# Causal feature-map attention and gated integer-weight feed-forward with two layer norms

A Trainium2 kernel in raw Bass, and a series of changes to it. Each change is traced through the code, then its result is given.

The kernel walks eight batches; each has 24 attention steps over four (query half, head group) chunks, and one list, `PLAN`, gives every engine its order of work. The tensor engine writes scores into the two `slot` PSUM tensors, the scalar engine turns them into `probs` (three slots) with `Exp`, gpsimd masks the diagonal blocks, and `weigh` sums context and denominator into `ctx_ps` and `den_ps`, with part of the denominator first added up in `acc` on the vector engine. Projections, transposes and the feed-forward matmuls are threaded between the steps and take turns on the `misc` banks, which in the ending also include the four `slot` banks. Features go through DRAM to fill `key_stack` and `query_stack`, and normalised rows in `x1` become the fp16 pair `x1T_hi` and `x1T_lo`. All order between engines comes from counting semaphores whose targets are worked out from batch and step numbers and from positions in `PLAN`.

## The inputs

The reference program's inputs, by name, type and shape:

~~~text
L0_attn_x: float32 [8, 1024, 256]
L0_attn_Wp: float32 [256, 40]
L0_attn_bp: float32 [40]
L0_attn_Wv: float32 [256, 256]
L0_attn_Wo: float32 [256, 256]
L0_ffn_w_gate: int32 [768, 256]
L0_ffn_w_up: int32 [768, 256]
L0_ffn_w_down: int32 [256, 768]
~~~

## The kernel

This version passes the check below.

~~~python
from contextlib import ExitStack
import concourse.bass as bass
from concourse import mybir
P = 128
ALU = mybir.AluOpType
ACT = mybir.ActivationFunctionType
AX = mybir.AxisListType
F32 = mybir.dt.float32
F16 = mybir.dt.float16
BF16 = mybir.dt.bfloat16
I32 = mybir.dt.int32
RMAX = bass.bass_isa.ReduceOp.max
DEPTH = 5
NF = 2 ** DEPTH
QUANT = 1.0 / 127.0
EPS = 1e-5
CH = 512
P_SLOTS = 3
HSLOTS = 3
LAG = 2
def seq_postln_kernel(nc, x, xT, Wp, bp, Wv, Wo, wgT, wuT, wdT, out):
    B, T, D = x.shape
    H = Wp.shape[1] // DEPTH
    DH = D // H
    F = wgT.shape[1]
    NT = T // P
    KD = D // P
    NG = H // 4
    NC = T // CH
    TC = CH // P
    M1 = F // P
    HD = H * DEPTH
    HT = NT // 2
    VZ = D + HD
    assert DH == 32 and NF == 32 and KD == 2 and NG == 2 and NC == 2 and M1 == 6 and NT == 8
    CHUNKS = [(c, g) for c in range(NC) for g in range(NG)]
    STEPS = [(q, c, g, j) for q, (c, g) in enumerate(CHUNKS) for j in range(TC * (c + 1))]
    NS = len(STEPS)
    NQ = len(CHUNKS)
    DIAG = [i for i, (q, c, g, j) in enumerate(STEPS) if j >= TC * c]
    ADD_FROM = {2: 3, 3: 1}
    ADDED = [i for i, (q, c, g, j) in enumerate(STEPS) if q in ADD_FROM and j >= ADD_FROM[q]]
    ADDS = [i for i in ADDED if STEPS[i][3] > ADD_FROM[STEPS[i][0]]]
    NA = len(ADD_FROM)
    LAST = {q: max(i for i, s in enumerate(STEPS) if s[0] == q) for q in range(NQ)}
    GROUP_END = {g: max(i for i, s in enumerate(STEPS) if s[2] == g) + 1 for g in range(NG)}
    GATES = NC * M1
    STACK_DMAS = 4 * 2
    def gate_pair(d, n):
        return [("gate", d, n), ("tanh", d, n), ("up", d, n), ("hidden", d, n)]
    def halves(d, n):
        return [("hid_hi", d, n), ("hid_lo", d, n)]
    def turn_x1(d, c):
        return [(kind, d, c, k) for k in range(KD) for kind in ("turn_x1", "split_x1")]
    def turn_f(d, g, c):
        return [("turn_f", d, g, c), ("phi", d, g, c)]
    def vz(d, *tiles):
        return [(kind, d, t) for t in tiles for kind in ("vz", "vz_out")]
    def project(d, c):
        return [(kind, d, c, s) for s in range(2) for kind in ("project", "residual")]
    def down(d, c, s):
        return [("down", d, c, s), ("ffn_residual", d, c, s)]
    def norm(ln, d, c):
        return [("stats", ln, d, c), ("rsqrt", ln, d, c)]
    BETWEEN = {
        0: [("stack", 0, 1)] + down(-1, 0, 0),
        1: down(-1, 0, 1) + norm(1, -1, 0),
        2: vz(1, 0, 1, 2) + [("apply", 1, -1, 0), ("store", -1, 0)],
        3: project(-1, 1) + norm(0, -1, 1),
        4: vz(1, 3, 4, 5) + [("load_x", 0), ("apply", 0, -1, 1), ("bias", 1, 0), ("squash", 1, 0)],
        5: vz(1, 6, 7) + [("features", 1, 0)],
        6: turn_x1(-1, 1) + [("load_xT", 2), ("bias", 1, 1), ("squash", 1, 1), ("features", 1, 1)],
        7: gate_pair(-1, 6),
        8: gate_pair(-1, 7) + halves(-1, 6),
        9: gate_pair(-1, 8) + halves(-1, 7),
        10: gate_pair(-1, 9) + halves(-1, 8),
        11: project(0, 0) + halves(-1, 9) + norm(0, 0, 0),
        12: gate_pair(-1, 10) + [("apply", 0, 0, 0)],
        13: gate_pair(-1, 11) + halves(-1, 10),
        14: turn_x1(0, 0) + halves(-1, 11),
        15: turn_f(1, 0, 0) + down(-1, 1, 0),
        16: turn_f(1, 0, 1) + down(-1, 1, 1) + norm(1, -1, 1) + [("phi_store", 1, 0)],
        17: gate_pair(0, 0),
        18: [("stack", 1, 0)] + gate_pair(0, 1) + halves(0, 0) + [("apply", 1, -1, 1), ("store", -1, 1)],
        19: gate_pair(0, 2) + halves(0, 1),
        20: gate_pair(0, 3) + halves(0, 2),
        21: gate_pair(0, 4) + halves(0, 3),
        22: gate_pair(0, 5) + halves(0, 4),
        23: halves(0, 5) + turn_f(1, 1, 0) + turn_f(1, 1, 1) + [("phi_store", 1, 1)],
    }
    BATCH_AT = {"stats": 2, "rsqrt": 2, "apply": 2}
    LAST_BETWEEN = {
        17: gate_pair(0, 0),
        18: halves(0, 0) + [("apply", 1, -1, 1), ("store", -1, 1)],
        19: gate_pair(0, 1),
        20: halves(0, 1),
        21: [], 22: [], 23: [],
    }
    def ending():
        b = B - 1
        return ([("sum", b, NS - 1), ("weigh", b, NS - 3)] + gate_pair(b, 2) + [("weigh", b, NS - 2), ("weigh", b, NS - 1)] + halves(b, 2)
                + [("normalise", b, NQ - 1)] + gate_pair(b, 3) + halves(b, 3) + gate_pair(b, 4) + halves(b, 4)
                + project(b, 1) + norm(0, b, 1) + gate_pair(b, 5) + halves(b, 5) + [("apply", 0, b, 1)]
                + down(b, 0, 0) + turn_x1(b, 1) + down(b, 0, 1)
                + gate_pair(b, 6) + gate_pair(b, 7) + halves(b, 6) + gate_pair(b, 8) + halves(b, 7)
                + gate_pair(b, 9) + halves(b, 8) + gate_pair(b, 10) + halves(b, 9) + gate_pair(b, 11) + halves(b, 10)
                + halves(b, 11) + norm(1, b, 0) + [("apply", 1, b, 0), ("store", b, 0)]
                + [step for s in range(2) for step in down(b, 1, s)
                   + [("stats_half", b, 1, s), ("apply_half", b, 1, s), ("store_half", b, 1, s)]])
    def between(b, i):
        found = []
        for what, *n in (LAST_BETWEEN if b == B - 1 and i in LAST_BETWEEN else BETWEEN)[i]:
            at = BATCH_AT.get(what, 1) - 1
            n[at] += b
            if 0 <= n[at] < B and (what not in ("load_x", "load_xT") or n[at] > 0):
                found += [(what, *n)]
        return found
    def first_projections():
        plan = [("scale",)]
        for h in range(2):
            plan += vz(0, *range(HT * h, HT * (h + 1))) + [("bias", 0, h), ("squash", 0, h), ("features", 0, h)]
        for c in range(NC):
            for g in range(NG):
                plan += turn_f(0, g, c)
        plan += [("phi_store", 0, 0), ("stack", 0, 0), ("phi_store", 0, 1), ("load_xT", 1)]
        return plan
    def attention(s):
        b, i = divmod(s, NS)
        plan = []
        if b < B:
            plan += [("scores", b, i), ("exps", b, i)]
            if i in DIAG:
                plan += [("mask", b, i)]
            if s == 0:
                plan += [("weights",)]
        if s >= 1 and (s - 1) % NS in ADDS and s <= B * NS:
            plan += [("sum", *divmod(s - 1, NS))]
        plan += between(b, i)
        if LAG <= s < B * NS - 1:
            b, i = divmod(s - LAG, NS)
            plan += [("weigh", b, i)] + [("normalise", b, q) for q in range(NQ) if LAST[q] == i]
        return plan
    PLAN = first_projections()
    for s in range(B * NS):
        PLAN += attention(s)
    ENDING = len(PLAN)
    PLAN += ending()
    FIRST_GATE = min(n for n, e in enumerate(PLAN) if e[0] == "gate")
    MISC, misc_uses, turn = {}, [0] * 6, 0
    for at, (what, *n) in enumerate(PLAN):
        if what in ("scale", "vz", "turn_f", "project", "turn_x1", "gate", "up", "down"):
            k = turn % (2 if at < ENDING else 6)
            MISC[(what, *n)] = (k, misc_uses[k])
            misc_uses[k] += 1
            turn += 1
    TURNS = {tuple(n): at for at, n in enumerate([n for what, *n in PLAN if what == "turn_f"])}
    NORM = {tuple(n): at for at, n in enumerate([n for what, *n in PLAN if what == "stats"])}
    with ExitStack() as ctx:
        def sb(name, shape, dt):
            return ctx.enter_context(nc.sbuf_tensor(name, shape, dt))
        def sem(name):
            return ctx.enter_context(nc.semaphore(name))
        xT_sb = sb("xT_sb", [P, KD, T], F32)
        x_sb = sb("x_sb", [P, NT, D], F32)
        vz_sb = sb("vz_sb", [P, 2, NT, VZ], F32)
        z_sb = sb("z_sb", [P, NT, HD], F32)
        u_sb = sb("u_sb", [P, NT * H, DEPTH], F32)
        feat = sb("feat", [P, NT * H, NF], F32)
        phi_hi = sb("phi_hi", [P, NG, T], F16)
        phi_lo = sb("phi_lo", [P, NG, T], F16)
        key_stack = sb("key_stack", [P, H, T], F16)
        query_stack = sb("query_stack", [P, H, T], F16)
        probs = sb("probs", [P, P_SLOTS, 4, CH], F32)
        ctxT = sb("ctxT", [P, NG, CH], F32)
        ctx_raw = sb("ctx_raw", [P, CH], F32)
        den_turned = sb("den_turned", [P, CH // 32, 32], F32)
        den_recip = sb("den_recip", [P, CH // 32, 1], F32)
        den_inv = sb("den_inv", [P, CH], F32)
        acc = sb("acc", [P, 4, CH], F32)
        x1 = sb("x1", [P, NT, D], F32)
        x1T_hi = sb("x1T_hi", [P, KD, T], F16)
        x1T_lo = sb("x1T_lo", [P, KD, T], F16)
        WN = KD * F
        HB = M1 * CH // 2
        work = sb("work", [P, 2 * HB + (2 + 2 + HSLOTS) * CH], F32)
        hid_hi = work[:, 0:HB].bitcast(F16).rearrange("p (m n) -> p m n", m=M1)
        hid_lo = work[:, HB:2 * HB].bitcast(F16).rearrange("p (m n) -> p m n", m=M1)
        tanh_g = work[:, 2 * HB:2 * HB + 2 * CH].rearrange("p (s n) -> p s n", s=2)
        gated = work[:, 2 * HB + 2 * CH:2 * HB + 4 * CH].rearrange("p (s n) -> p s n", s=2)
        hid = work[:, 2 * HB + 4 * CH:2 * HB + (4 + HSLOTS) * CH].rearrange("p (s n) -> p s n", s=HSLOTS)
        w_int = [work[:, n * WN:(n + 1) * WN].bitcast(I32) for n in range(3)]
        w_rest = work[:, 3 * WN:4 * WN]
        wvp_sb = sb("wvp_sb", [P, KD, VZ], F32)
        bp_sb = sb("bp_sb", [P, HD], F32)
        wo_sb = sb("wo_sb", [P, KD, D], F32)
        w_parts = sb("w_parts", [P, 3, 3, WN], BF16)
        ident = sb("ident", [P, P], F32)
        ones = sb("ones", [P, 32], F32)
        scale_row = sb("scale_row", [1, P], F32)
        feat_scale = sb("feat_scale", [P, 1], F32)
        neg_half = sb("neg_half", [P, TC], F32)
        bn = sb("bn", [P, TC, 6], F32)
        mv = sb("mv", [P, TC, 2], F32)
        var_eps = sb("var_eps", [P, TC], F32)
        rstd = sb("rstd", [P, TC], F32)
        w_max = sb("w_max", [P, 4], F32)
        w_gmax = sb("w_gmax", [P, 4], F32)
        rest_max = sb("rest_max", [P, 3], F32)
        w_one = sb("w_one", [P, 2], F32)
        w_prod = sb("w_prod", [P, 1], F32)
        w_inv = sb("w_inv", [P, 1], F32)
        hid_scale = sb("hid_scale", [P, 1], F32)
        out_scale = sb("out_scale", [P, 1], F32)
        wide = sb("wide", [1, 1], I32)
        slot = [ctx.enter_context(nc.psum_tensor(f"slot{n}", [P, 2, CH], F32)) for n in range(2)]
        ctx_ps = ctx.enter_context(nc.psum_tensor("ctx_ps", [P, CH], F32))
        den_ps = ctx.enter_context(nc.psum_tensor("den_ps", [P, CH], F32))
        misc = [ctx.enter_context(nc.psum_tensor(f"misc{n}", [P, CH], F32)) for n in range(2)]
        misc += [slot[n][:, k, :] for n in range(2) for k in range(2)]
        xT_in = sem("xT_in")
        x_in = sem("x_in")
        weights_in = sem("weights_in")
        ints_in = sem("ints_in")
        wo_in = sem("wo_in")
        phi_stored = [sem(f"phi{g}_stored") for g in range(NG)]
        stacks_in = [sem(f"stacks{g}_in") for g in range(NG)]
        out_stored = [sem(f"out{c}_stored") for c in range(NC)]
        ident_ready = sem("ident_ready")
        consts_ready = sem("consts_ready")
        scale_ready = sem("scale_ready")
        misc_filled = [sem(f"misc{n}_filled") for n in range(6)]
        misc_drained = [sem(f"misc{n}_drained") for n in range(6)]
        slot_filled = [sem(f"slot{n}_filled") for n in range(2)]
        slot_drained = [sem(f"slot{n}_drained") for n in range(2)]
        z_ready = sem("z_ready")
        u_ready = sem("u_ready")
        feat_ready = sem("feat_ready")
        phi_hi_ready = sem("phi_hi_ready")
        masked = sem("masked")
        pv_done = sem("pv_done")
        ctx_out = sem("ctx_out")
        den_out = sem("den_out")
        summed = sem("summed")
        acc_used = sem("acc_used")
        den_recip_ready = sem("den_recip_ready")
        den_inv_ready = sem("den_inv_ready")
        ctxT_ready = sem("ctxT_ready")
        bn_ready = sem("bn_ready")
        mv_ready = sem("mv_ready")
        var_ready = sem("var_ready")
        rstd_ready = sem("rstd_ready")
        ln_done = sem("ln_done")
        x1T_hi_ready = sem("x1T_hi_ready")
        tanh_ready = sem("tanh_ready")
        gated_ready = sem("gated_ready")
        hid_hi_ready = sem("hid_hi_ready")
        hid_lo_ready = sem("hid_lo_ready")
        split_step = sem("split_step")
        w_max_ready = sem("w_max_ready")
        w_gmax_ready = sem("w_gmax_ready")
        ffn_scale_step = sem("ffn_scale_step")
        weights_split = sem("weights_split")
        phi_dram = nc.dram_tensor("phi_dram", (2, H * NF, T), F16, kind="Internal").ap()
        x_v = x.rearrange("b (t p) d -> b p t d", p=P)
        xT_v = xT.rearrange("b (k p) t -> b p k t", p=P)
        out_v = out.rearrange("b (t p) d -> b p t d", p=P)
        block = ctx.enter_context(nc.Block())
        @block.sync
        def _(sp):
            def load_xT(b):
                k, n = MISC["vz", b - 1, NT - 1]
                sp.wait_ge(misc_filled[k], n + 1)
                sp.dma_start(xT_sb[:, :, :], xT_v[b, :, :, :]).then_inc(xT_in, 16)
            def load_x(b):
                k, n = MISC["project", b - 1, 1, 1]
                sp.wait_ge(misc_drained[k], n + 1)
                sp.dma_start(x_sb[:, :, :], x_v[b, :, :, :]).then_inc(x_in, 16)
            def phi_store(b, g):
                for c in range(NC):
                    k, n = MISC["turn_f", b, g, c]
                    sp.wait_ge(misc_drained[k], n + 1)
                if b >= 1:
                    sp.wait_ge(stacks_in[g], 16 * STACK_DMAS * b)
                for r, part in enumerate((phi_hi, phi_lo)):
                    sp.dma_start(phi_dram[r, g * P:(g + 1) * P, :], part[:, g, :]).then_inc(phi_stored[g], 16)
            def stack(b, g):
                if b >= 1:
                    sp.wait_ge(slot_filled[1], NS * (b - 1) + GROUP_END[g])
                sp.wait_ge(phi_stored[g], 16 * 2 * (b + 1))
                for q in range(4):
                    for dest, r in ((key_stack, q // 2), (query_stack, q % 2)):
                        sp.dma_start(dest[32 * q:32 * q + 32, 4 * g:4 * g + 4, :],
                                     phi_dram[r, g * P:(g + 1) * P, :].rearrange("(h p) n -> p h n", p=NF))\
                            .then_inc(stacks_in[g], 16)
            def store_half(b, c, s):
                sp.wait_ge(ln_done, TC * len(NORM) + 2 * (s + 1))
                tiles = slice(TC * c + 2 * s, TC * c + 2 * s + 2)
                sp.dma_start(out_v[b, :, tiles, :], x1[:, tiles, :]).then_inc(out_stored[c], 16)
            def store(b, c):
                sp.wait_ge(ln_done, TC * (NORM[1, b, c] + 1))
                sp.dma_start(out_v[b, :, TC * c:TC * (c + 1), :],
                             x1[:, TC * c:TC * (c + 1), :]).then_inc(out_stored[c], 16)
            sp.dma_start(xT_sb[:, :, :], xT_v[0, :, :, :]).then_inc(xT_in, 16)
            sp.dma_start(wvp_sb[:, :, 0:D], Wv.rearrange("(k p) n -> p k n", p=P)).then_inc(weights_in, 16)
            sp.dma_start(wvp_sb[:, :, D:VZ], Wp.rearrange("(k p) n -> p k n", p=P)).then_inc(weights_in, 16)
            sp.dma_start(bp_sb[:, :], bp.rearrange("(a n) -> a n", a=1).partition_broadcast(P)).then_inc(weights_in, 16)
            for n, w in enumerate((wgT, wuT)):
                sp.dma_start(w_int[n].rearrange("p (k n) -> p k n", k=KD),
                             w.rearrange("(k p) n -> p k n", p=P)).then_inc(ints_in, 16)
            sp.dma_start(w_int[2].rearrange("p (m n) -> p m n", m=M1),
                         wdT.rearrange("(m p) n -> p m n", p=P)).then_inc(ints_in, 16)
            sp.dma_start(wo_sb[:, :, :], Wo.rearrange("(k p) n -> p k n", p=P)).then_inc(wo_in, 16)
            sp.dma_start(x_sb[:, :, :], x_v[0, :, :, :]).then_inc(x_in, 16)
            for what, *n in PLAN:
                if what == "load_xT":
                    load_xT(*n)
                elif what == "load_x":
                    load_x(*n)
                elif what == "phi_store":
                    phi_store(*n)
                elif what == "stack":
                    stack(*n)
                elif what == "store":
                    store(*n)
                elif what == "store_half":
                    store_half(*n)
            for c in range(NC):
                sp.wait_ge(out_stored[c], 16 * (B + (c == NC - 1)))
        @block.gpsimd
        def _(pool):
            pool.memset(ident[:, :], 0.0).then_inc(ident_ready, 1)
            pool.memset(neg_half[:, :], -0.5).then_inc(consts_ready, 1)
            pool.memset(ones[:, :], 1.0).then_inc(consts_ready, 1)
            pool.wait_ge(ident_ready, 1)
            pool.affine_select(out=ident[:, :], in_=ident[:, :], compare_op=ALU.not_equal, fill=1.0,
                               base=0, pattern=[[-1, P]], channel_multiplier=1).then_inc(ident_ready, 1)
            def mask(b, i):
                q, c, g, j = STEPS[i]
                off = P * j - CH * c
                s = NS * b + i
                for p in range(2):
                    pool.wait_ge(slot_drained[p], s + 1)
                tile = probs[:, s % P_SLOTS, :, off:off + P]
                pool.affine_select(out=tile, in_=tile, compare_op=ALU.is_ge, fill=0.0, base=0,
                                   pattern=[[0, 4], [1, P]], channel_multiplier=-1).then_inc(masked, 1)
            def rsqrt(ln, b, c):
                pool.wait_ge(var_ready, NORM[ln, b, c] + 1)
                pool.tensor_tensor(rstd[:, :], var_eps[:, :], neg_half[:, :], ALU.pow).then_inc(rstd_ready, 1)
            def rsqrt_half(b, c, s):
                pool.wait_ge(var_ready, len(NORM) + s + 1)
                cols = slice(2 * s, 2 * s + 2)
                pool.tensor_tensor(rstd[:, cols], var_eps[:, cols], neg_half[:, cols], ALU.pow).then_inc(rstd_ready, 1)
            def hidden_lo(b, n):
                pool.wait_ge(hid_hi_ready, GATES * b + n + 1)
                pool.tensor_tensor(hid_lo[:, n % M1, :], hid[:, n % HSLOTS, :],
                                   hid_hi[:, n % M1, :], ALU.subtract).then_inc(hid_lo_ready, 1)
            for what, *n in PLAN:
                if what == "mask":
                    mask(*n)
                elif what == "rsqrt":
                    rsqrt(*n)
                elif what == "stats_half":
                    rsqrt_half(*n)
                elif what == "hid_lo":
                    hidden_lo(*n)
                elif what == "weights":
                    pool.wait_ge(w_max_ready, 4)
                    pool.partition_all_reduce(w_gmax[:, :], w_max[:, :], P, RMAX).then_inc(w_gmax_ready, 1)
        @block.scalar
        def _(act):
            def vz_out(b, t):
                k, n = MISC["vz", b, t]
                act.wait_ge(misc_filled[k], n + 1)
                act.activation(vz_sb[:, b % 2, t, :], misc[k][:, 0:VZ], ACT.Copy).then_inc(misc_drained[k], 1)
            def squash(b, h):
                act.wait_ge(z_ready, 2 * b + h + 1)
                act.activation(u_sb[:, HT * H * h:HT * H * (h + 1), :].rearrange("p a d -> p (a d)"),
                               z_sb[:, HT * h:HT * (h + 1), :].rearrange("p t n -> p (t n)"),
                               ACT.Tanh, scale=0.5).then_inc(u_ready, 1)
            def phi_high(b, g, c):
                k, n = MISC["turn_f", b, g, c]
                act.wait_ge(misc_filled[k], n + 1)
                if b == 0 and g == 0 and c == 0:
                    act.wait_ge(scale_ready, 1)
                if b >= 1 and c == 0:
                    act.wait_ge(phi_stored[g], 16 * 2 * b)
                act.activation(phi_hi[:, g, CH * c:CH * (c + 1)], misc[k][:, :], ACT.Copy,
                               scale=feat_scale[:, 0:1]).then_inc(phi_hi_ready, 1)
            def exps(b, i):
                q, c, g, j = STEPS[i]
                off = max(P * j - CH * c, 0)
                s = NS * b + i
                if s >= P_SLOTS:
                    act.wait_ge(pv_done, s - P_SLOTS + 1)
                    b2, i2 = divmod(s - P_SLOTS, NS)
                    if i2 in ADDED:
                        i2 += i2 not in ADDS
                        act.wait_ge(summed, len(ADDS) * b2 + ADDS.index(i2) + 1)
                for p in range(2):
                    act.wait_ge(slot_filled[p], s + 1)
                    act.activation(probs[:, s % P_SLOTS, 2 * p:2 * p + 2, off:CH],
                                   slot[p][:, :, off:CH], ACT.Exp).then_inc(slot_drained[p], 1)
            def x1_high(b, c, k2):
                k, n = MISC["turn_x1", b, c, k2]
                act.wait_ge(misc_filled[k], n + 1)
                act.activation(x1T_hi[:, k2, CH * c:CH * (c + 1)], misc[k][:, :],
                               ACT.Copy).then_inc(x1T_hi_ready, 1)
            def gate_tanh(b, n):
                k, u = MISC["gate", b, n]
                act.wait_ge(misc_filled[k], u + 1)
                act.activation(tanh_g[:, n % 2, :], misc[k][:, :], ACT.Tanh,
                               scale=0.5 * QUANT).then_inc(tanh_ready, 1)
            def hidden_hi(b, n):
                k, u = MISC["up", b, n]
                act.wait_ge(misc_drained[k], u + 1)
                act.activation(hid_hi[:, n % M1, :], hid[:, n % HSLOTS, :], ACT.Copy).then_inc(hid_hi_ready, 1)
            for what, *n in PLAN:
                if what == "vz_out":
                    vz_out(*n)
                elif what == "squash":
                    squash(*n)
                elif what == "phi":
                    phi_high(*n)
                elif what == "exps":
                    exps(*n)
                elif what == "split_x1":
                    x1_high(*n)
                elif what == "tanh":
                    gate_tanh(*n)
                elif what == "hid_hi":
                    hidden_hi(*n)
        @block.vector
        def _(dve):
            def bias_add(b, h):
                for t in (HT * (h + 1) - 2, HT * (h + 1) - 1):
                    k, n = MISC["vz", b, t]
                    dve.wait_ge(misc_drained[k], n + 1)
                dve.tensor_tensor(z_sb[:, HT * h:HT * (h + 1), :], vz_sb[:, b % 2, HT * h:HT * (h + 1), D:VZ],
                                  bp_sb[:, :].rearrange("p (a n) -> p a n", a=1).to_broadcast([P, HT, HD]),
                                  ALU.add).then_inc(z_ready, 1)
            def features(b, h):
                rows = slice(HT * H * h, HT * H * (h + 1))
                dve.wait_ge(u_ready, 2 * b + h + 1)
                for m in range(DEPTH):
                    w = 2 ** m
                    if m >= 1:
                        dve.wait_ge(feat_ready, DEPTH * (2 * b + h) + m)
                    dve.tensor_tensor(feat[:, rows, w:2 * w], feat[:, rows, 0:w],
                                      u_sb[:, rows, m:m + 1].to_broadcast([P, HT * H, w]),
                                      ALU.mult).then_inc(feat_ready, 1)
            def phi_low(b, g, c):
                k, n = MISC["turn_f", b, g, c]
                cols = slice(CH * c, CH * (c + 1))
                dve.wait_ge(phi_hi_ready, TURNS[b, g, c] + 1)
                dve.scalar_tensor_tensor(out=phi_lo[:, g, cols], in0=misc[k][:, :],
                                         scalar=feat_scale[:, 0:1], in1=phi_hi[:, g, cols],
                                         op0=ALU.mult, op1=ALU.subtract).then_inc(misc_drained[k], 1)
            def add_up(b, i):
                q, c, g, j = STEPS[i]
                off = max(P * j - CH * c, 0)
                s = NS * b + i
                own = probs[:, s % P_SLOTS, :, off:CH]
                count = len(ADDS) * b + ADDS.index(i)
                if i in DIAG:
                    dve.wait_ge(masked, len(DIAG) * b + DIAG.index(i) + 1)
                else:
                    for p in range(2):
                        dve.wait_ge(slot_drained[p], s + 1)
                if j == ADD_FROM[q] + 1:
                    used = NA * b + list(ADD_FROM).index(q)
                    if used:
                        dve.wait_ge(acc_used, used)
                    dve.tensor_tensor(acc[:, :, :], probs[:, (s - 1) % P_SLOTS, :, :], own, ALU.add).then_inc(summed, 1)
                else:
                    dve.wait_ge(summed, count)
                    dve.tensor_tensor(acc[:, :, off:CH], acc[:, :, off:CH], own, ALU.add).then_inc(summed, 1)
            def normalise(b, q):
                c, g = CHUNKS[q]
                Q = NQ * b + q
                dve.wait_ge(pv_done, NS * b + LAST[q] + 1)
                if q in ADD_FROM:
                    dve.wait_ge(acc_used, NA * b + list(ADD_FROM).index(q) + 1)
                if Q >= 1:
                    dve.wait_ge(ctxT_ready, Q)
                dve.tensor_copy(ctx_raw[:, :], ctx_ps[:, :]).then_inc(ctx_out, 1)
                dve.transpose(den_turned[:, :, :].rearrange("p a n -> p (a n)"), den_ps[:, :]).then_inc(den_out, 1)
                dve.wait_ge(den_out, Q + 1)
                dve.reciprocal(den_recip[:, :, :], den_turned[:, :, 0:1]).then_inc(den_recip_ready, 1)
                dve.wait_ge(den_recip_ready, Q + 1)
                dve.transpose(den_inv[:, :].rearrange("p (a n) -> p a n", n=32),
                              den_recip[:, :, :].to_broadcast([P, CH // 32, 32])).then_inc(den_inv_ready, 1)
                dve.wait_ge(den_inv_ready, Q + 1)
                dve.wait_ge(ctx_out, Q + 1)
                dve.tensor_tensor(ctxT[:, g, :], ctx_raw[:, :], den_inv[:, :], ALU.mult)\
                    .then_inc(ctxT_ready, 1)
            def residual(b, c, s):
                k, n = MISC["project", b, c, s]
                t = TC * c + 2 * s
                if s == 0:
                    dve.wait_ge(x_in, 16 * (b + 1))
                    if b >= 1:
                        dve.wait_ge(out_stored[c], 16 * b)
                dve.wait_ge(misc_filled[k], n + 1)
                dve.tensor_tensor(x1[:, t:t + 2, :], misc[k][:, :].rearrange("p (t n) -> p t n", t=2),
                                  x_sb[:, t:t + 2, :], ALU.add).then_inc(misc_drained[k], 1)
            def ffn_residual(b, c, s):
                k, n = MISC["down", b, c, s]
                t = TC * c + 2 * s
                dve.wait_ge(misc_filled[k], n + 1)
                dve.scalar_tensor_tensor(out=x1[:, t:t + 2, :].rearrange("p t n -> p (t n)"),
                                         in0=misc[k][:, :], scalar=out_scale[:, 0:1],
                                         in1=x1[:, t:t + 2, :].rearrange("p t n -> p (t n)"),
                                         op0=ALU.mult, op1=ALU.add).then_inc(misc_drained[k], 1)
            def stats(ln, b, c):
                done = NORM[ln, b, c]
                if done >= 1:
                    dve.wait_ge(ln_done, TC * done)
                for s in range(TC // 2):
                    k, n = MISC[("project", "down")[ln], b, c, s]
                    dve.wait_ge(misc_drained[k], n + 1)
                    for t in (2 * s, 2 * s + 1):
                        dve.bn_stats(bn[:, t, :], x1[:, TC * c + t, :]).then_inc(bn_ready, 1)
                dve.wait_ge(bn_ready, TC * (done + 1))
                for t in range(TC):
                    dve.bn_aggr(mv[:, t, :], bn[:, t, :]).then_inc(mv_ready, 1)
                dve.wait_ge(mv_ready, TC * (done + 1))
                dve.tensor_scalar(var_eps[:, :], mv[:, :, 1], EPS, None, ALU.add).then_inc(var_ready, 1)
            def stats_half(b, c, s):
                done = len(NORM)
                k, n = MISC["down", b, c, s]
                dve.wait_ge(misc_drained[k], n + 1)
                if s == 0:
                    dve.wait_ge(ln_done, TC * done)
                for t in (2 * s, 2 * s + 1):
                    dve.bn_stats(bn[:, t, :], x1[:, TC * c + t, :]).then_inc(bn_ready, 1)
                dve.wait_ge(bn_ready, TC * done + 2 * (s + 1))
                for t in (2 * s, 2 * s + 1):
                    dve.bn_aggr(mv[:, t, :], bn[:, t, :]).then_inc(mv_ready, 1)
                dve.wait_ge(mv_ready, TC * done + 2 * (s + 1))
                dve.tensor_scalar(var_eps[:, 2 * s:2 * s + 2], mv[:, 2 * s:2 * s + 2, 1], EPS, None,
                                  ALU.add).then_inc(var_ready, 1)
            def apply_half(b, c, s):
                dve.wait_ge(rstd_ready, len(NORM) + s + 1)
                for t in (2 * s, 2 * s + 1):
                    row = x1[:, TC * c + t, :]
                    dve.tensor_scalar(row, row, mv[:, t, 0:1], rstd[:, t:t + 1],
                                      ALU.subtract, ALU.mult).then_inc(ln_done, 1)
            def apply(ln, b, c):
                dve.wait_ge(rstd_ready, NORM[ln, b, c] + 1)
                for t in range(TC):
                    row = x1[:, TC * c + t, :]
                    dve.tensor_scalar(row, row, mv[:, t, 0:1], rstd[:, t:t + 1],
                                      ALU.subtract, ALU.mult).then_inc(ln_done, 1)
            def x1_low(b, c, k2):
                k, n = MISC["turn_x1", b, c, k2]
                cols = slice(CH * c, CH * (c + 1))
                dve.wait_ge(x1T_hi_ready, KD * (NC * b + c) + k2 + 1)
                dve.tensor_tensor(x1T_lo[:, k2, cols], misc[k][:, :], x1T_hi[:, k2, cols],
                                  ALU.subtract).then_inc(misc_drained[k], 1)
            def hidden(b, n):
                at = GATES * b + n
                k, u = MISC["gate", b, n]
                dve.wait_ge(tanh_ready, at + 1)
                if at >= 2:
                    k2, u2 = MISC[("up", *divmod(at - 2, GATES))]
                    dve.wait_ge(misc_drained[k2], u2 + 1)
                dve.scalar_tensor_tensor(out=gated[:, n % 2, :], in0=tanh_g[:, n % 2, :], scalar=1.0,
                                         in1=misc[k][:, :], op0=ALU.add, op1=ALU.mult)\
                    .then_inc(misc_drained[k], 1)
                dve.wait_ge(misc_drained[k], u + 1)
                k, u = MISC["up", b, n]
                dve.wait_ge(misc_filled[k], u + 1)
                if at >= HSLOTS:
                    dve.wait_ge(hid_lo_ready, at - HSLOTS + 1)
                dve.scalar_tensor_tensor(out=hid[:, n % HSLOTS, :], in0=gated[:, n % 2, :],
                                         scalar=hid_scale[:, 0:1], in1=misc[k][:, :],
                                         op0=ALU.mult, op1=ALU.mult).then_inc(misc_drained[k], 1)
            def constants():
                dve.memset(feat[:, :, 0:1], 1.0)
                row = scale_row[:, :].rearrange("a (h f) -> a h f", h=4)
                for m in range(DEPTH + 1):
                    c_m = sum(2.0 ** -l for l in range(max(m, 1), DEPTH + 1)) / DEPTH
                    lo, hi = (0, 1) if m == 0 else (2 ** (m - 1), 2 ** m)
                    ins = dve.memset(row[:, :, lo:hi], c_m ** 0.5)
                ins.then_inc(consts_ready, 1)
                k, n = MISC["scale",]
                dve.wait_ge(misc_filled[k], n + 1)
                dve.tensor_copy(feat_scale[:, :], misc[k][:, 0:1]).then_inc(misc_drained[k], 1)
                dve.wait_ge(misc_drained[k], n + 1)
                dve.sem_inc(scale_ready, 1)
                dve.wait_ge(weights_in, 16 * 3)
            def split_weights():
                dve.wait_ge(ints_in, 16 * 3)
                for n in range(3):
                    dve.tensor_copy(w_parts[:, n, 0, :], w_int[n]).then_inc(split_step, 1)
                    dve.tensor_reduce(w_max[:, n:n + 1], w_int[n], AX.X, ALU.max,
                                      apply_absolute_value=True).then_inc(w_max_ready, 1)
                    dve.wait_ge(split_step, 3 * n + 1)
                    dve.tensor_tensor(w_rest[:, :], w_int[n], w_parts[:, n, 0, :], ALU.subtract)\
                        .then_inc(split_step, 1)
                    dve.wait_ge(split_step, 3 * n + 2)
                    dve.tensor_reduce(rest_max[:, n:n + 1], w_rest[:, :], AX.X, ALU.max,
                                      apply_absolute_value=True).then_inc(split_step, 1)
                    dve.wait_ge(split_step, 3 * n + 3)
                dve.tensor_reduce(w_max[:, 3:4], rest_max[:, :], AX.X, ALU.max).then_inc(w_max_ready, 1)
                dve.wait_ge(w_gmax_ready, 1)
                chain = 0
                def scaled(ins):
                    nonlocal chain
                    chain += 1
                    ins.then_inc(ffn_scale_step, 1)
                    dve.wait_ge(ffn_scale_step, chain)
                scaled(dve.tensor_scalar(w_one[:, :], w_gmax[:, 0:2], 1.0, None, ALU.max))
                scaled(dve.tensor_tensor(w_prod[:, :], w_one[:, 0:1], w_one[:, 1:2], ALU.mult))
                scaled(dve.reciprocal(w_inv[:, :], w_prod[:, :]))
                scaled(dve.tensor_scalar(hid_scale[:, :], w_inv[:, :], 0.25, None, ALU.mult))
                scaled(dve.tensor_scalar(out_scale[:, :], w_prod[:, :], 2.0 * QUANT ** 3, None, ALU.mult))
                scaled(dve.tensor_scalar(wide[:, :], w_gmax[0:1, 3:4], 0.0, None, ALU.is_gt))
                rest_left = dve.value_load(wide[0:1, 0:1], min_val=0, max_val=1)
                with dve.If(rest_left == 1):
                    steps = 9
                    for n in range(3):
                        dve.tensor_tensor(w_rest[:, :], w_int[n], w_parts[:, n, 0, :], ALU.subtract)\
                            .then_inc(split_step, 1)
                        dve.wait_ge(split_step, steps + 4 * n + 1)
                        dve.tensor_copy(w_parts[:, n, 1, :], w_rest[:, :]).then_inc(split_step, 1)
                        dve.wait_ge(split_step, steps + 4 * n + 2)
                        dve.tensor_tensor(w_rest[:, :], w_rest[:, :], w_parts[:, n, 1, :], ALU.subtract)\
                            .then_inc(split_step, 1)
                        dve.wait_ge(split_step, steps + 4 * n + 3)
                        dve.tensor_copy(w_parts[:, n, 2, :], w_rest[:, :]).then_inc(split_step, 1)
                        dve.wait_ge(split_step, steps + 4 * n + 4)
                dve.end_ifs()
                dve.tensor_copy(w_one[:, :], w_gmax[:, 0:2]).then_inc(weights_split, 1)
            for what, *n in PLAN:
                if what == "scale":
                    constants()
                elif what == "bias":
                    bias_add(*n)
                elif what == "features":
                    features(*n)
                elif what == "phi":
                    phi_low(*n)
                elif what == "weights":
                    split_weights()
                elif what == "sum":
                    add_up(*n)
                elif what == "normalise":
                    normalise(*n)
                elif what == "residual":
                    residual(*n)
                elif what == "stats":
                    stats(*n)
                elif what == "apply":
                    apply(*n)
                elif what == "stats_half":
                    stats_half(*n)
                elif what == "apply_half":
                    apply_half(*n)
                elif what == "split_x1":
                    x1_low(*n)
                elif what == "hidden":
                    hidden(*n)
                elif what == "ffn_residual":
                    ffn_residual(*n)
        @block.tensor
        def _(pe):
            def claim(*name):
                k, n = MISC[name]
                if n >= 1:
                    pe.wait_ge(misc_drained[k], n)
                elif k >= 2:
                    pe.wait_ge(slot_drained[(k - 2) // 2], B * NS)
                return k
            def scale():
                pe.wait_ge(consts_ready, 3)
                pe.wait_ge(ident_ready, 2)
                k, _ = MISC["scale",]
                pe.matmul(misc[k][:, 0:1], scale_row[:, :], ones[0:1, 0:1], start=True, stop=True)\
                    .then_inc(misc_filled[k], 1)
                pe.wait_ge(weights_in, 16 * 3)
            def project_in(b, t):
                k = claim("vz", b, t)
                if t == 0:
                    pe.wait_ge(xT_in, 16 * (b + 1))
                for d in range(KD):
                    mm = pe.matmul(misc[k][:, 0:VZ], xT_sb[:, d, t * P:(t + 1) * P], wvp_sb[:, d, :],
                                   start=(d == 0), stop=(d == KD - 1))
                mm.then_inc(misc_filled[k], 1)
            def turn_features(b, g, c):
                pe.wait_ge(feat_ready, DEPTH * (2 * b + c + 1))
                tiles = feat[:, :, :].rearrange("p (t h) f -> p t (h f)", h=H)
                k = claim("turn_f", b, g, c)
                for t in range(TC):
                    mm = pe.transpose(misc[k][:, t * P:(t + 1) * P],
                                      tiles[:, TC * c + t, g * P:(g + 1) * P], ident[:, :])
                mm.then_inc(misc_filled[k], 1)
            def scores(b, i):
                q, c, g, j = STEPS[i]
                off = max(P * j - CH * c, 0)
                s = NS * b + i
                if c == 0 and j == 0:
                    pe.wait_ge(stacks_in[g], 16 * STACK_DMAS * (b + 1))
                for p in range(2):
                    if s >= 1:
                        pe.wait_ge(slot_drained[p], s)
                    for k in range(2):
                        h = 4 * g + 2 * p + k
                        mm = pe.matmul(slot[p][:, k, off:CH], key_stack[:, h, P * j:P * (j + 1)],
                                       query_stack[:, h, CH * c + off:CH * (c + 1)], start=True, stop=True)
                    mm.then_inc(slot_filled[p], 1)
            def weigh(b, i):
                q, c, g, j = STEPS[i]
                off = max(P * j - CH * c, 0)
                first, final = j == 0, j == TC * (c + 1) - 1
                s = NS * b + i
                if i == 0:
                    pe.wait_ge(u_ready, 2 * (b + 1))
                if i in DIAG:
                    pe.wait_ge(masked, len(DIAG) * b + DIAG.index(i) + 1)
                else:
                    for p in range(2):
                        pe.wait_ge(slot_drained[p], s + 1)
                if first and NQ * b + q >= 1:
                    pe.wait_ge(ctx_out, NQ * b + q)
                for k in range(4):
                    h = 4 * g + k
                    mm = pe.matmul(ctx_ps[32 * k:32 * k + 32, off:CH], vz_sb[:, b % 2, j, 32 * h:32 * h + 32],
                                   probs[:, s % P_SLOTS, k, off:CH], start=first, stop=final)
                if i not in ADDED:
                    if first and NQ * b + q >= 1:
                        pe.wait_ge(den_out, NQ * b + q)
                    for k in range(4):
                        mm = pe.matmul(den_ps[32 * k:32 * k + 32, off:CH], ones[:, :],
                                       probs[:, s % P_SLOTS, k, off:CH], start=first, stop=final)
                mm.then_inc(pv_done, 1)
                if i in ADDED and final:
                    pe.wait_ge(summed, len(ADDS) * b + ADDS.index(i) + 1)
                    for k in range(4):
                        mm = pe.matmul(den_ps[32 * k:32 * k + 32, :], ones[:, :], acc[:, k, :], start=False, stop=True)
                    mm.then_inc(acc_used, 1)
            def project(b, c, s):
                if s == 0:
                    pe.wait_ge(ctxT_ready, NQ * b + NG * (c + 1))
                    if b == 0 and c == 0:
                        pe.wait_ge(wo_in, 16)
                k = claim("project", b, c, s)
                for t in (2 * s, 2 * s + 1):
                    for g in range(NG):
                        mm = pe.matmul(misc[k][:, (t % 2) * D:(t % 2 + 1) * D],
                                       ctxT[:, g, t * P:(t + 1) * P], wo_sb[:, g, :],
                                       start=(g == 0), stop=(g == NG - 1))
                mm.then_inc(misc_filled[k], 1)
            def turn_x1(b, c, k2):
                pe.wait_ge(ln_done, TC * (NORM[0, b, c] + 1))
                k = claim("turn_x1", b, c, k2)
                for t in range(TC):
                    mm = pe.transpose(misc[k][:, t * P:(t + 1) * P],
                                      x1[:, TC * c + t, k2 * P:(k2 + 1) * P], ident[:, :])
                mm.then_inc(misc_filled[k], 1)
            def gate_up(what, b, n, parts):
                w = ("gate", "up").index(what)
                c, m = divmod(n, M1)
                if w == 0 and m == 0:
                    for k2 in range(KD):
                        k, u = MISC["turn_x1", b, c, k2]
                        pe.wait_ge(misc_drained[k], u + 1)
                k = claim(what, b, n)
                terms = [(a, e, d) for e in range(parts) for d in range(KD) for a in (x1T_hi, x1T_lo)]
                for at, (a, e, d) in enumerate(terms):
                    mm = pe.matmul(misc[k][:, :], w_parts[:, w, e, d * F + m * P:d * F + (m + 1) * P],
                                   a[:, d, CH * c:CH * (c + 1)], start=(at == 0), stop=(at == len(terms) - 1))
                mm.then_inc(misc_filled[k], 1)
            def down(b, c, s, parts):
                k = claim("down", b, c, s)
                for t in (2 * s, 2 * s + 1):
                    terms = [(a, e, m) for e in range(parts) for m in range(M1) for a in (hid_hi, hid_lo)]
                    for at, (a, e, m) in enumerate(terms):
                        if t == 0 and e == 0 and a is hid_hi:
                            pe.wait_ge(hid_lo_ready, GATES * b + M1 * c + m + 1)
                        mm = pe.matmul(misc[k][:, (t % 2) * D:(t % 2 + 1) * D],
                                       a[:, m, t * P:(t + 1) * P],
                                       w_parts[:, 2, e, m * D:(m + 1) * D],
                                       start=(at == 0), stop=(at == len(terms) - 1))
                mm.then_inc(misc_filled[k], 1)
            def walk(plan, parts=None):
                for what, *n in plan:
                    if what == "scale":
                        scale()
                    elif what == "vz":
                        project_in(*n)
                    elif what == "turn_f":
                        turn_features(*n)
                    elif what == "scores":
                        scores(*n)
                    elif what == "weigh":
                        weigh(*n)
                    elif what == "project":
                        project(*n)
                    elif what == "turn_x1":
                        turn_x1(*n)
                    elif what in ("gate", "up"):
                        gate_up(what, *n, parts)
                    elif what == "down":
                        down(*n, parts)
            walk(PLAN[:FIRST_GATE])
            pe.wait_ge(weights_split, 1)
            rest_left = pe.value_load(wide[0:1, 0:1], min_val=0, max_val=1)
            with pe.If(rest_left == 0):
                walk(PLAN[FIRST_GATE:], 1)
            with pe.Else():
                walk(PLAN[FIRST_GATE:], 3)
_OUTS = [((8, 1024, 256), 'float32')]
def kernel(L0_attn_x, L0_attn_Wp, L0_attn_bp, L0_attn_Wv, L0_attn_Wo, L0_ffn_w_gate, L0_ffn_w_up, L0_ffn_w_down):
    import numpy as _np
    import concourse.bacc as _bacc
    from concourse import mybir as _mybir
    from concourse.bass_utils import run_bass_kernel_spmd as _run
    lay = {
        "x": L0_attn_x,
        "xT": _np.asarray(L0_attn_x).transpose(0, 2, 1),
        "Wp": L0_attn_Wp, "bp": L0_attn_bp, "Wv": L0_attn_Wv, "Wo": L0_attn_Wo,
        "wgT": _np.asarray(L0_ffn_w_gate).T, "wuT": _np.asarray(L0_ffn_w_up).T,
        "wdT": _np.asarray(L0_ffn_w_down).T,
    }
    nc = _bacc.Bacc("TRN2", target_bir_lowering=False, num_devices=1)
    arrays, args = {}, []
    for name, a in lay.items():
        a = _np.ascontiguousarray(a)
        arrays[f"in_{name}_dram"] = a
        args.append(nc.dram_tensor(f"in_{name}_dram", a.shape, _mybir.dt.from_np(a.dtype), kind="ExternalInput").ap())
    for i, (shape, dtype) in enumerate(_OUTS):
        dt = _mybir.dt.from_np(_np.dtype(dtype))
        args.append(nc.dram_tensor(f"out_{i}_dram", shape, dt, kind="ExternalOutput").ap())
    seq_postln_kernel(nc, *args)
    r = _run(nc, [arrays], core_ids=[0])
    return r.results[0]["out_0_dram"]
~~~

## The check

Each version is built for the chip and then run in the instruction-level simulator with its race detector on. The run must end, and the outputs must be finite and agree with the reference within bounds. A version can fail by a data race (a PSUM bank conflict among them), a semaphore race, a deadlock, NaN or inf, wrong values, a read of memory that it has not written, or a refusal by the build. The simulator fills memory that was never written with NaN and refuses most reads of bytes that still belong to an earlier tile.

## Change 1, to the kernel above

~~~diff
--- before.py
+++ after.py
@@ -301,6 +301,11 @@
                 sp.dma_start(out_v[b, :, TC * c:TC * (c + 1), :],
                              x1[:, TC * c:TC * (c + 1), :]).then_inc(out_stored[c], 16)
             sp.dma_start(xT_sb[:, :, :], xT_v[0, :, :, :]).then_inc(xT_in, 16)
+            tr = sem("tr")
+            sp.wait_ge(consts_ready, 3)
+            for k in range(2):
+                sp.dma_start(x1T_hi[:, k, 0:128], key_stack[:, 0, k*128:(k+1)*128], transpose=True).then_inc(tr, 16)
+            sp.wait_ge(tr, 32)
             sp.dma_start(wvp_sb[:, :, 0:D], Wv.rearrange("(k p) n -> p k n", p=P)).then_inc(weights_in, 16)
             sp.dma_start(wvp_sb[:, :, D:VZ], Wp.rearrange("(k p) n -> p k n", p=P)).then_inc(weights_in, 16)
             sp.dma_start(bp_sb[:, :], bp.rearrange("(a n) -> a n", a=1).partition_broadcast(P)).then_inc(weights_in, 16)
@@ -328,6 +333,7 @@
                 sp.wait_ge(out_stored[c], 16 * (B + (c == NC - 1)))
         @block.gpsimd
         def _(pool):
+            pool.memset(key_stack[:, 0, :], 0.0)
             pool.memset(ident[:, :], 0.0).then_inc(ident_ready, 1)
             pool.memset(neg_half[:, :], -0.5).then_inc(consts_ready, 1)
             pool.memset(ones[:, :], 1.0).then_inc(consts_ready, 1)
@@ -359,8 +365,6 @@
                     mask(*n)
                 elif what == "rsqrt":
                     rsqrt(*n)
-                elif what == "stats_half":
-                    rsqrt_half(*n)
                 elif what == "hid_lo":
                     hidden_lo(*n)
                 elif what == "weights":
@@ -392,10 +396,6 @@
                 s = NS * b + i
                 if s >= P_SLOTS:
                     act.wait_ge(pv_done, s - P_SLOTS + 1)
-                    b2, i2 = divmod(s - P_SLOTS, NS)
-                    if i2 in ADDED:
-                        i2 += i2 not in ADDS
-                        act.wait_ge(summed, len(ADDS) * b2 + ADDS.index(i2) + 1)
                 for p in range(2):
                     act.wait_ge(slot_filled[p], s + 1)
                     act.activation(probs[:, s % P_SLOTS, 2 * p:2 * p + 2, off:CH],
@@ -451,7 +451,7 @@
             def phi_low(b, g, c):
                 k, n = MISC["turn_f", b, g, c]
                 cols = slice(CH * c, CH * (c + 1))
-                dve.wait_ge(phi_hi_ready, TURNS[b, g, c] + 1)
+                dve.wait_ge(phi_hi_ready, NG * NC * b + NG * c + g + 1)
                 dve.scalar_tensor_tensor(out=phi_lo[:, g, cols], in0=misc[k][:, :],
                                          scalar=feat_scale[:, 0:1], in1=phi_hi[:, g, cols],
                                          op0=ALU.mult, op1=ALU.subtract).then_inc(misc_drained[k], 1)
~~~

The change adds a `key_stack` memset and two transposing DMAs into `x1T_hi`, drops the `rsqrt_half` call and the `summed` wait in `exps`, and recomputes the `phi_hi_ready` count in `phi_low`. Two things are to be checked: whether that count matches the order in which `phi_high` runs in every batch, and whether `rstd_ready` reaches the values `apply_half` waits for.

`phi_high` raises `phi_hi_ready` in the order of the `turn_f` entries. Batch 0 runs c outside g, which `NG * NC * b + NG * c + g + 1` matches. Later batches run `turn_f(1, 0, 0)`, `turn_f(1, 0, 1)`, then g = 1. The second needs 4b + 2 but asks for 4b + 3, which arises at step 23, behind the bank that this `phi_low` must drain. That stall first stands at step 16.

`PLAN` holds 31 `stats` entries, so `rsqrt` takes `rstd_ready` to 31. `apply_half` asks for 32 and 33, which `rsqrt_half` supplied. That stall lies in the ending.

Step 14 of batch 0 comes before both. `add_up(0, 12)` reads `probs` slots 2 and 0, filled by steps 11 and 12. `exps(0, 14)` writes slot 2 again, columns 256 to 511. `act.wait_ge(pv_done, s - P_SLOTS + 1)` asks for 12, which covers the tensor engine's read of step 11, and `slot_filled` covers the scores. The removed wait asked for `summed` 1, the end of that add. The exponentials can land while the vector engine still reads slot 2.

Verdict: it fails with a data race.

Result: the version failed with a data race.

~~~text
RaceCondition: Single-core race (core 0)
WRITE(probs) without proper synchronization with prior op READ(probs) which is DVE instruction #82, but this WRITE is only synchronized with DVE instructions through #66.
Prior Instruction I-2854 : DVE TensorTensor wait:S[masked]>=9 out=[dt.float32@acc_set:[[2048, 128], [1, 2048]]] in=[dt.float32@probs_set+4096:[[6144, 128], [1, 2048]], dt.float32@probs_set:[[6144, 128], [1, 2048]]] op=AluOpType.add  update:S[summed]++1
Current Instruction I-1135 : ACT Activation wait:S[slot0_filled]>=15 out=[dt.float32@probs_set+4352:[[6144, 128], [512, 2], [1, 256]]] in=[dt.float32@slot0_set+256:[[1024, 128], [512, 2], [1, 256]], 0, 1, 0] func=ActivationFunctionType.Exp  update:S[slot0_drained]++1
~~~

## Change 2, to the kernel above

This one passes the check and is taken as given; a later change starts from it.

~~~diff
--- before.py
+++ after.py
@@ -301,6 +301,11 @@
                 sp.dma_start(out_v[b, :, TC * c:TC * (c + 1), :],
                              x1[:, TC * c:TC * (c + 1), :]).then_inc(out_stored[c], 16)
             sp.dma_start(xT_sb[:, :, :], xT_v[0, :, :, :]).then_inc(xT_in, 16)
+            tr = sem("tr")
+            sp.wait_ge(consts_ready, 3)
+            for k in range(2):
+                sp.dma_start(x1T_hi[:, k, 0:128], key_stack[:, 0, k*128:(k+1)*128], transpose=True).then_inc(tr, 16)
+            sp.wait_ge(tr, 32)
             sp.dma_start(wvp_sb[:, :, 0:D], Wv.rearrange("(k p) n -> p k n", p=P)).then_inc(weights_in, 16)
             sp.dma_start(wvp_sb[:, :, D:VZ], Wp.rearrange("(k p) n -> p k n", p=P)).then_inc(weights_in, 16)
             sp.dma_start(bp_sb[:, :], bp.rearrange("(a n) -> a n", a=1).partition_broadcast(P)).then_inc(weights_in, 16)
@@ -328,6 +333,7 @@
                 sp.wait_ge(out_stored[c], 16 * (B + (c == NC - 1)))
         @block.gpsimd
         def _(pool):
+            pool.memset(key_stack[:, 0, :], 0.0)
             pool.memset(ident[:, :], 0.0).then_inc(ident_ready, 1)
             pool.memset(neg_half[:, :], -0.5).then_inc(consts_ready, 1)
             pool.memset(ones[:, :], 1.0).then_inc(consts_ready, 1)
~~~

## Change 3, on top of change 2

~~~diff
--- before.py
+++ after.py
@@ -649,8 +649,6 @@
                     phi_low(*n)
                 elif what == "weights":
                     split_weights()
-                elif what == "sum":
-                    add_up(*n)
                 elif what == "normalise":
                     normalise(*n)
                 elif what == "residual":
@@ -659,10 +657,6 @@
                     stats(*n)
                 elif what == "apply":
                     apply(*n)
-                elif what == "stats_half":
-                    stats_half(*n)
-                elif what == "apply_half":
-                    apply_half(*n)
                 elif what == "split_x1":
                     x1_low(*n)
                 elif what == "hidden":
@@ -675,8 +669,6 @@
                 k, n = MISC[name]
                 if n >= 1:
                     pe.wait_ge(misc_drained[k], n)
-                elif k >= 2:
-                    pe.wait_ge(slot_drained[(k - 2) // 2], B * NS)
                 return k
             def scale():
                 pe.wait_ge(consts_ready, 3)
~~~

The change removes the vector engine's calls of `add_up`, `stats_half` and `apply_half`, and the `slot_drained` wait in `claim` for the first use of a `misc` entry that aliases a `slot` bank. Two things are to be checked: whether each such bank is drained by `exps` before `claim` hands it out, and whether every wait on `summed` in `exps` and `weigh` is still met.

357 bank turns precede the ending and 357 % 6 is 3, so `gate` of batch 7, n = 2 takes `misc[3]`, a bank of `slot[0]`, and its `up` takes `misc[4]`, a bank of `slot[1]`, each for the first time. Before them `scores(7, 23)` asks for `slot_drained` 191, while `exps(7, 23)` makes the 192nd drain. Without the removed wait, these banks are handed out unordered against that read. This fault lies in the ending.

`summed` is raised inside `add_up`, whose call the diff removes, so it stays at 0. In `exps(0, 14)`, `s - P_SLOTS` is 11, which is in `ADDED` but not in `ADDS`, so `i2` becomes 12 and the wait asks for `summed` 1.

The scalar engine stops there with `slot_drained` at 14. `scores(0, 15)` asks for 15, so the tensor engine stops. `mask(0, 14)` asks for 15, so gpsimd stops. `x1_low` of step 14 waits for `x1_high`, which stands behind `exps(0, 14)`, so the vector engine stops. The deadlock falls in batch 0, long before the ending.

Verdict: it deadlocks.

Result: the version deadlocked.

~~~text
DeadlockException: Deadlock detected!
simulate(): machine quiescent with 18 timeline(s) still parked — deadlock:
  The program has branches, so an instruction said to be still to come may never run.
  Core 0: ACT is stuck at I-1139 (EventSemaphore, just before kernel.py:407): summed (Sem138) is 0 and must be >= 1. Nothing found on this core adds to it.
  Core 0: PE is stuck at I-5274 (Matmult, kernel.py:707): slot
~~~

## Change 4, to the kernel above

~~~diff
--- before.py
+++ after.py
@@ -38,7 +38,7 @@
     NS = len(STEPS)
     NQ = len(CHUNKS)
     DIAG = [i for i, (q, c, g, j) in enumerate(STEPS) if j >= TC * c]
-    ADD_FROM = {2: 3, 3: 1}
+    ADD_FROM = {2: 1, 3: 1}
     ADDED = [i for i, (q, c, g, j) in enumerate(STEPS) if q in ADD_FROM and j >= ADD_FROM[q]]
     ADDS = [i for i in ADDED if STEPS[i][3] > ADD_FROM[STEPS[i][0]]]
     NA = len(ADD_FROM)
@@ -400,6 +400,12 @@
                     act.wait_ge(slot_filled[p], s + 1)
                     act.activation(probs[:, s % P_SLOTS, 2 * p:2 * p + 2, off:CH],
                                    slot[p][:, :, off:CH], ACT.Exp).then_inc(slot_drained[p], 1)
+            def context_out(b, q):
+                Q = NQ * b + q
+                act.wait_ge(pv_done, NS * b + LAST[q] + 1)
+                if Q >= 1:
+                    act.wait_ge(ctxT_ready, Q)
+                act.activation(ctx_raw[:, :], ctx_ps[:, :], ACT.Copy).then_inc(ctx_out, 1)
             def x1_high(b, c, k2):
                 k, n = MISC["turn_x1", b, c, k2]
                 act.wait_ge(misc_filled[k], n + 1)
@@ -423,6 +429,8 @@
                     phi_high(*n)
                 elif what == "exps":
                     exps(*n)
+                elif what == "normalise":
+                    context_out(*n)
                 elif what == "split_x1":
                     x1_high(*n)
                 elif what == "tanh":
@@ -480,9 +488,6 @@
                 dve.wait_ge(pv_done, NS * b + LAST[q] + 1)
                 if q in ADD_FROM:
                     dve.wait_ge(acc_used, NA * b + list(ADD_FROM).index(q) + 1)
-                if Q >= 1:
-                    dve.wait_ge(ctxT_ready, Q)
-                dve.tensor_copy(ctx_raw[:, :], ctx_ps[:, :]).then_inc(ctx_out, 1)
                 dve.transpose(den_turned[:, :, :].rearrange("p a n -> p (a n)"), den_ps[:, :]).then_inc(den_out, 1)
                 dve.wait_ge(den_out, Q + 1)
                 dve.reciprocal(den_recip[:, :, :], den_turned[:, :, 0:1]).then_inc(den_recip_ready, 1)
~~~

The change starts the `acc` summation of chunk 2 at step 1 instead of 3 and moves the copy of `ctx_ps` into `ctx_raw`, with its `ctxT_ready` wait, from `normalise` to a scalar-engine `context_out`. Two things are to be checked: whether `normalise` overwrites `den_turned` and `den_inv` only after their previous reads, and whether `context_out` sits in the scalar stream where its waits can be met.

`den_turned` is read by `dve.reciprocal(den_recip[:, :, :], den_turned[:, :, 0:1])`, and the call that reads it passes `dve.wait_ge(den_recip_ready, Q + 1)` before it goes on. `den_inv` is last read by the multiply into `ctxT`. The next call rewrites it after waiting for `den_out` and `den_recip_ready`, both raised by instructions queued behind that multiply. The Trainium skill, in "PSUM — Partial Sum Buffer", calls the VectorE queue strict FIFO, so both old reads are over.

`PLAN` puts each `normalise` behind `weigh` of step `LAST[q]`: 3, 7, 15 or 23. `context_out` asks for that `weigh` in `pv_done`, whose `exps` is earlier in the scalar stream, and for `ctxT_ready` at Q, from the call before, which also frees `ctx_raw`. `normalise` asks for `ctx_out` at Q + 1, and `context_out` waits for nothing of that same call, so no circle forms.

With `ADD_FROM` 1, chunk 2 sends step 8 straight to `den_ps` and adds at steps 10 to 15. `exps(0, 12)` asks for `summed` 1, from `add_up(0, 10)`, the reader of its slot 0.

Verdict: it passes the check.

Result: the version passed the check.
